# A change to a kernel

A Trainium2 kernel in raw Bass. Each change is traced through the code before it is run; then its result is given, and at the end why.

## The inputs

From the reference program:

~~~python
kernel_name = 'mk_adj_preln_d1_adj_r2_d83e45'
_drawn_inputs = setup_inputs
def setup_inputs(seed: int=0):
    np.random.seed(seed)
    _w = jnp.asarray
    def _rec_inputs():
        import jax
        import jax.numpy as jnp
        _gk = jax.random.key(seed)
        x = -0.0005207 + 1.001 * jax.random.normal(jax.random.fold_in(_gk, 1), (16, 512, 128), jnp.float32)
        _a = jax.random.bernoulli(jax.random.fold_in(_gk, 2), 0.015625, (16, 512, 512))
        _a = jnp.logical_or(_a, jnp.swapaxes(_a, -1, -2))
        _a = jnp.logical_or(_a, jnp.eye(512, dtype=bool))
        _af = _a.astype(jnp.float32)
        _af = _af * jax.random.uniform(jax.random.fold_in(_gk, 3), (16, 512, 512), jnp.float32, 0.05, 1)
        adj = _af
        return (x, adj)
    x, adj = _rec_inputs()
    def _L0_gnn_setup():
        import jax, jax.numpy as jnp
        import numpy as np
        B, N, F = (8, 512, 128)
        OUT, REL = (128, 16)
        NADJ = 7
        key = jax.random.key(seed)
        k0, k1, k2, k3, k4 = jax.random.split(key, 5)
        features = jax.random.normal(k0, (B, N, F), dtype=jnp.float32)
        A1 = jax.random.uniform(k1, (B, N, N), dtype=jnp.float32)
        A2 = jax.random.uniform(k2, (B, N, N), dtype=jnp.float32)
        W = jax.random.normal(k3, (NADJ, F + REL, OUT), dtype=jnp.float32) * 0.05
        W_edges = jnp.ones((NADJ, REL), dtype=jnp.float32)
        b = jax.random.uniform(k4, (N, OUT), dtype=jnp.float32, minval=-0.05, maxval=0.05)
        return {'features': features, 'A1': A1, 'A2': A2, 'W': W, 'W_edges': W_edges, 'b': b}
    _L0_gnn_all = _L0_gnn_setup()
    _L0_gnn_in = {k: v for k, v in _L0_gnn_all.items() if k in ('W', 'W_edges', 'b')}
    del _L0_gnn_all
    return {'x': x, 'adj': adj, 'L0_gnn_W': _L0_gnn_in['W'], 'L0_gnn_W_edges': _L0_gnn_in['W_edges'], 'L0_gnn_b': _L0_gnn_in['b']}
def setup_inputs(seed=0):
    import zlib
    import numpy as np
    out = dict(_drawn_inputs(seed))
    spreads = {'L0_gnn_W_edges': (1.0, 0.2)}
    factors = {'L0_gnn_b': 7.198}
    for name, (base, spread) in spreads.items():
        noise = np.random.default_rng([zlib.crc32(name.encode()), seed]).standard_normal(out[name].shape)
        drawn = base * np.exp(spread * noise) if base else spread * noise
        out[name] = jnp.asarray(drawn.astype(out[name].dtype))
    for name, factor in factors.items():
        out[name] = (out[name] * factor).astype(out[name].dtype)
    return out
~~~

## The kernel

This version passes the check below.

~~~python
from contextlib import ExitStack
import concourse.bass as bass
from concourse import mybir
ALU = mybir.AluOpType
ACT = mybir.ActivationFunctionType
F32 = mybir.dt.float32
F32R = mybir.dt.float32r
EPS = 1e-5
P = 128
H_RELS = (2, 5, 6)
AT_RELS = (3, 4)
A_RELS = (0, 1)
ORDER = H_RELS + AT_RELS + A_RELS
NPROD = len(ORDER)
NPB = 4
ORDER_A = A_RELS + AT_RELS
WARM_UP = 6
GROUP = 32
DVE_CHUNKS = 2
def gnn_kernel(nc: bass.Bass, x: bass.AP, xT: bass.AP, adj: bass.AP, adjT: bass.AP, W: bass.AP,
               W_edgesT: bass.AP, biasT: bass.AP, outT: bass.AP):
    B, N, F = x.shape
    R, FE, O = W.shape
    REL = FE - F
    C = N // P
    assert F == P and O == P and N == C * P and N <= 512 and C * GROUP == P and R == NPROD and B % 2 == 0 and B >= 6
    x_dram = x.rearrange("b (c p) f -> b p c f", p=P)
    adj_dram = adj.rearrange("b (c p) m -> b p c m", p=P)
    adjT_dram = adjT.rearrange("b (c p) n -> b p c n", p=P)
    with ExitStack() as ctx:
        def sb(name, shape, dt=F32):
            return ctx.enter_context(nc.sbuf_tensor(name, shape, dt))
        def pair(name, shape, dt=F32):
            return [sb(f"{name}{i}", shape, dt) for i in range(2)]
        def bank(name):
            return ctx.enter_context(nc.psum_tensor(name, [P, 512], F32))
        def sem(name):
            return ctx.enter_context(nc.semaphore(name))
        x_sb = pair("x_sb", [P, C, F])
        xT_sb = pair("xT_sb", [P, N])
        adj_sb = pair("adj_sb", [P, C, N])
        adjT_sb = pair("adjT_sb", [P, C, N])
        h = pair("h", [P, C, F])
        h_hi = pair("h_hi", [P, C, F], F32R)
        h_lo = pair("h_lo", [P, C, F], F32R)
        hT_hi = pair("hT_hi", [P, N], F32R)
        hT_lo = pair("hT_lo", [P, N], F32R)
        a_hi = pair("a_hi", [P, C, N], F32R)
        a_lo = pair("a_lo", [P, C, N], F32R)
        aT_hi = pair("aT_hi", [P, C, N], F32R)
        aT_lo = pair("aT_lo", [P, C, N], F32R)
        x_bias = pair("x_bias", [P, N])
        sums = pair("sums", [P, 2, C])
        sum_parts = pair("sum_parts", [P, C, GROUP // 4, 2, 2], F32R)
        sumsT = pair("sumsT", [P, N], F32R)
        best = pair("best", [P, N])
        o_sb = pair("o_sb", [P, N])
        stats = sb("stats", [P, C, 6])
        mean_var = sb("mean_var", [P, C, 2])
        var_eps = sb("var_eps", [P, C])
        std = sb("std", [P, C])
        rstd = sb("rstd", [P, C])
        shift = sb("shift", [P, C])
        table_load = sb("table_load", [P, 1])
        wait_carrier = sb("wait_carrier", [P, 1])
        gT_hi = sb("gT_hi", [P, N], F32R)
        gT_lo = sb("gT_lo", [P, N], F32R)
        g_hi = sb("g_hi", [P, N], F32R)
        g_lo = sb("g_lo", [P, N], F32R)
        ident = sb("ident", [P, P])
        ident_r = sb("ident_r", [P, P], F32R)
        w_sb = sb("w_sb", [P, R, O])
        w_hi = sb("w_hi", [P, R, O], F32R)
        w_lo = sb("w_lo", [P, R, O], F32R)
        w_rel = sb("w_rel", [REL, R, O])
        w_edge = sb("w_edge", [REL, R])
        bias_sb = sb("bias_sb", [P, N])
        c_col = sb("c_col", [P, R])
        c_hi = sb("c_hi", [P, R], F32R)
        c_lo = sb("c_lo", [P, R])
        c_parts = sb("c_parts", [P, 4, C, GROUP // 4, 2, 2])
        c_rows = sb("c_rows", [P, 4, O], F32R)
        bank_gT = bank("bank_gT")
        bank_g = bank("bank_g")
        bank_h = bank("bank_h")
        bank_s = bank("bank_s")
        bank_p = [bank(f"bank_p{i}") for i in range(NPB)]
        x_in = [sem(f"x_in{i}") for i in range(2)]
        xT_in = [sem(f"xT_in{i}") for i in range(2)]
        adj_in = [sem(f"adj_in{i}") for i in range(2)]
        adjT_in = [sem(f"adjT_in{i}") for i in range(2)]
        stored = [sem(f"stored{i}") for i in range(2)]
        adj0_in = [sem(f"adj0_in{c}") for c in range(C)]
        wrel_in = sem("wrel_in")
        w_in = sem("w_in")
        bias_in = sem("bias_in")
        ident_zeroed = sem("ident_zeroed")
        ident_ready = sem("ident_ready")
        w_hi_ready = sem("w_hi_ready")
        w_lo_ready = sem("w_lo_ready")
        c_psum = sem("c_psum")
        c_step = sem("c_step")
        crow_psum = sem("crow_psum")
        crow_ready = sem("crow_ready")
        stats_done = sem("stats_done")
        aggr_done = sem("aggr_done")
        vareps_ready = sem("vareps_ready")
        std_ready = sem("std_ready")
        rstd_ready = sem("rstd_ready")
        shift_ready = sem("shift_ready")
        h_ready = sem("h_ready")
        identr_ready = sem("identr_ready")
        h0hi_ready = sem("h0hi_ready")
        hhi_ready = sem("hhi_ready")
        hlo_ready = sem("hlo_ready")
        xb_ready = sem("xb_ready")
        ahi_ready = sem("ahi_ready")
        alo_dve = sem("alo_dve")
        alo_ready = sem("alo_ready")
        aThi_ready = sem("aThi_ready")
        aTlo_pool = sem("aTlo_pool")
        aTlo_dve = sem("aTlo_dve")
        hT_psum = sem("hT_psum")
        hThi_ready = sem("hThi_ready")
        hTlo_ready = sem("hTlo_ready")
        sumhi_ready = sem("sumhi_ready")
        sumlo_ready = sem("sumlo_ready")
        sumsT_psum = sem("sumsT_psum")
        sumsT_ready = sem("sumsT_ready")
        gT_psum = sem("gT_psum")
        gThi_ready = sem("gThi_ready")
        gTlo_ready = sem("gTlo_ready")
        g_psum = sem("g_psum")
        ghi_ready = sem("ghi_ready")
        glo_ready = sem("glo_ready")
        prod_psum = sem("prod_psum")
        best_begun = sem("best_begun")
        best_done = sem("best_done")
        out_ready = sem("out_ready")
        last_out_ready = sem("last_out_ready")
        NBEST = NPROD - 1
        POOL_CHUNKS = C - DVE_CHUNKS
        FIRST, LAST = 2, B - 2
        def landed(b, q, skipped=0):
            return (b - q) * 8 + 16 * (1 - skipped)
        def pipeline(engine_type, step):
            for b in range(1, FIRST):
                step(b, b % 2, False)
            with nc.Fori(FIRST // 2, LAST // 2, engines=[engine_type], hint_back_edge=True) as two:
                for q in range(2):
                    step(two * 2 + q, q, False)
            for b in range(LAST, B):
                step(b, b % 2, b == B - 1)
        block = ctx.enter_context(nc.Block())
        @block.sync
        def _(sp):
            def load(b, q):
                sp.wait_ge(h_ready, b - 1)
                sp.dma_start(x_sb[q][:, :, :], x_dram[b]).then_inc(x_in[q], 16)
                sp.wait_ge(alo_ready, (b - 1) * C - 1)
                sp.wait_ge(alo_dve, 1)
                sp.dma_start(adj_sb[q][:, :, :], adj_dram[b]).then_inc(adj_in[q], 16)
                sp.wait_ge(aTlo_pool, (b - 1) * POOL_CHUNKS)
                sp.wait_ge(aTlo_dve, (b - 1) * DVE_CHUNKS)
                sp.dma_start(adjT_sb[q][:, :, :], adjT_dram[b]).then_inc(adjT_in[q], 16)
                sp.wait_ge(xb_ready, b - 1)
                sp.dma_start(xT_sb[q][:, :], xT[b]).then_inc(xT_in[q], 16)
            def store(b, q):
                sp.wait_ge(out_ready, b + 1)
                sp.dma_start(outT[b], o_sb[q][:, :]).then_inc(stored[q], 16)
            def step(b, q, last):
                if not (isinstance(b, int) and b + 2 >= B):
                    load(b + 2, q)
                store(b - 1, 1 - q)
            sp.dma_start(x_sb[0][:, :, :], x_dram[0]).then_inc(x_in[0], 16)
            sp.dma_start(w_edge[:, :], W_edgesT).then_inc(wrel_in, 16)
            sp.dma_start(w_rel[:, :, :], W[:, F:, :].rearrange("r d o -> d r o")).then_inc(wrel_in, 16)
            for c in range(C):
                sp.dma_start(adj_sb[0][:, c, :], adj_dram[0][:, c, :]).then_inc(adj0_in[c], 16)
            sp.dma_start(w_sb[:, :, :], W[:, :F, :].rearrange("r f o -> f r o")).then_inc(w_in, 16)
            sp.dma_start(adjT_sb[0][:, :, :], adjT_dram[0]).then_inc(adjT_in[0], 16)
            sp.dma_start(x_sb[1][:, :, :], x_dram[1]).then_inc(x_in[1], 16)
            sp.dma_start(adj_sb[1][:, :, :], adj_dram[1]).then_inc(adj_in[1], 16)
            sp.dma_start(adjT_sb[1][:, :, :], adjT_dram[1]).then_inc(adjT_in[1], 16)
            sp.dma_start(bias_sb[:, :], biasT).then_inc(bias_in, 16)
            sp.dma_start(xT_sb[0][:, :], xT[0]).then_inc(xT_in[0], 16)
            sp.dma_start(xT_sb[1][:, :], xT[1]).then_inc(xT_in[1], 16)
            load(2, 0)
            pipeline(mybir.EngineType.SP, step)
            sp.wait_ge(last_out_ready, 1)
            sp.dma_start(outT[B - 1], o_sb[(B - 1) % 2][:, :]).then_inc(stored[(B - 1) % 2], 16)
            for q in range(2):
                sp.wait_ge(stored[q], 16 * (B // 2))
        @block.gpsimd
        def _(pool):
            def split_adj_lo(b, q, again):
                if again:
                    pool.wait_ge(gT_psum, b - 1)
                for c in range(C if again or b > 0 else C - 1):
                    pool.wait_ge(ahi_ready, b * C + c + 1)
                    nc.gpsimd.tensor_tensor(a_lo[q][:, c, :], adj_sb[q][:, c, :], a_hi[q][:, c, :].bitcast(F32),
                                            ALU.subtract).then_inc(alo_ready, 1)
            def split_adjT_lo(b, q, again):
                if again:
                    pool.wait_ge(g_psum, b - 1)
                for c in range(DVE_CHUNKS, C):
                    pool.wait_ge(aThi_ready, b * C + c + 1)
                    nc.gpsimd.tensor_tensor(aT_lo[q][:, c, :], adjT_sb[q][:, c, :], aT_hi[q][:, c, :].bitcast(F32),
                                            ALU.subtract).then_inc(aTlo_pool, 1)
            def add_bias(b, q, again):
                pool.wait_ge(xT_in[q], landed(b, q))
                if again:
                    pool.wait_ge(out_ready, b - 1)
                nc.gpsimd.tensor_tensor(x_bias[q][:, :], xT_sb[q][:, :], bias_sb[:, :], ALU.add).then_inc(xb_ready, 1)
            def finish(b, q, again):
                pool.wait_ge(xb_ready, b + 1)
                if again:
                    pool.wait_ge(stored[q], landed(b, q, 1))
                pool.wait_ge(best_done, (b + 1) * NBEST)
                nc.gpsimd.tensor_tensor(o_sb[q][:, :], best[q][:, :], x_bias[q][:, :], ALU.add).then_inc(out_ready, 1)
            def step(b, q, last):
                nb, nq = b + 1, 1 - q
                finish(b - 1, nq, not (isinstance(b, int) and b <= 2))
                if not last:
                    split_adj_lo(nb, nq, True)
                    add_bias(nb, nq, True)
                    split_adjT_lo(nb, nq, True)
            nc.gpsimd.memset(ident[:, :], 0.0).then_inc(ident_zeroed, 1)
            pool.wait_ge(ident_zeroed, 1)
            nc.gpsimd.affine_select(out=ident[:, :], in_=ident[:, :], compare_op=ALU.not_equal, fill=1.0,
                                    base=0, pattern=[[-1, P]], channel_multiplier=1).then_inc(ident_ready, 1)
            split_adj_lo(0, 0, False)
            split_adjT_lo(0, 0, False)
            split_adj_lo(1, 1, False)
            split_adjT_lo(1, 1, False)
            pool.wait_ge(bias_in, 16)
            add_bias(0, 0, False)
            add_bias(1, 1, False)
            pipeline(mybir.EngineType.Pool, step)
        @block.scalar
        def _(act):
            def std_of(b):
                act.wait_ge(vareps_ready, b + 1)
                nc.scalar.activation(std[:, :], var_eps[:, :], ACT.Sqrt).then_inc(std_ready, 1)
            def split_adj(b, q, chunks, again):
                for c in chunks:
                    if isinstance(b, int) and b == 0:
                        act.wait_ge(adj0_in[c], 16)
                    elif c == 0:
                        act.wait_ge(adj_in[q], landed(b, q, 1 - q))
                    if again and c == 0:
                        act.wait_ge(gT_psum, b - 1)
                        act.wait_ge(sumlo_ready, b - 1)
                    nc.scalar.activation(a_hi[q][:, c, :], adj_sb[q][:, c, :], ACT.Copy,
                                         accum_out=sums[q][:, 0, c:c + 1]).then_inc(ahi_ready, 1)
            def split_adjT(b, q, chunks, again):
                for c in chunks:
                    if c == 0:
                        act.wait_ge(adjT_in[q], landed(b, q))
                        if again:
                            act.wait_ge(g_psum, b - 1)
                    nc.scalar.activation(aT_hi[q][:, c, :], adjT_sb[q][:, c, :], ACT.Copy,
                                         accum_out=sums[q][:, 1, c:c + 1]).then_inc(aThi_ready, 1)
            def make_h(b, q, again):
                act.wait_ge(shift_ready, b + 1)
                if again:
                    act.wait_ge(hT_psum, b - 1)
                    act.wait_ge(hlo_ready, b - 1)
                for c in range(C):
                    last = nc.scalar.activation(h[q][:, c, :], x_sb[q][:, c, :], ACT.Relu,
                                                bias=shift[:, c:c + 1], scale=rstd[:, c:c + 1])
                last.then_inc(h_ready, 1)
            def split_h(b, q, again):
                act.wait_ge(h_ready, b + 1)
                if again:
                    act.wait_ge(g_psum, b - 1)
                nc.scalar.activation(h_hi[q][:, :, :], h[q][:, :, :], ACT.Copy).then_inc(hhi_ready, 1)
            def split_hT(b, q, again):
                act.wait_ge(hT_psum, b + 1)
                if again:
                    act.wait_ge(prod_psum, (b - 2) * NPROD + len(H_RELS))
                nc.scalar.activation(hT_hi[q][:, :], bank_h[:, 0:N], ACT.Copy).then_inc(hThi_ready, 1)
            def split_gT(b, first):
                act.wait_ge(gT_psum, b + 1)
                if not first:
                    act.wait_ge(prod_psum, b * NPROD - len(A_RELS))
                nc.scalar.activation(gT_hi[:, :], bank_gT[:, 0:N], ACT.Copy).then_inc(gThi_ready, 1)
            def split_g(b, first):
                act.wait_ge(g_psum, b + 1)
                if not first:
                    act.wait_ge(prod_psum, b * NPROD)
                nc.scalar.activation(g_hi[:, :], bank_g[:, 0:N], ACT.Copy).then_inc(ghi_ready, 1)
            def begin_best(b, q, again):
                r = ORDER[0]
                act.wait_ge(prod_psum, b * NPROD + 1)
                if again:
                    act.wait_ge(out_ready, b - 1)
                nc.scalar.activation(best[q][:, :], bank_p[0][:, 0:N], ACT.Identity,
                                     bias=c_col[:, r:r + 1]).then_inc(best_begun, 1)
            def copy_sumsT(b, q, again):
                act.wait_ge(sumsT_psum, b + 1)
                if again:
                    act.wait_ge(prod_psum, (b - 1) * NPROD)
                for c in range(C):
                    rows = slice(c * GROUP, (c + 1) * GROUP)
                    last = nc.scalar.activation(sumsT[q][rows, c * P:(c + 1) * P], bank_s[rows, 0:P], ACT.Copy)
                last.then_inc(sumsT_ready, 1)
            def step(b, q, last):
                nb, nq = b + 1, 1 - q
                if not last:
                    split_adj(nb, nq, range(C), True)
                    split_adjT(nb, nq, range(0, 2), True)
                    std_of(nb)
                split_gT(b, False)
                copy_sumsT(b, q, not (isinstance(b, int) and b < 2))
                begin_best(b, q, not (isinstance(b, int) and b < 2))
                if not last:
                    make_h(nb, nq, True)
                    split_h(nb, nq, True)
                    split_adjT(nb, nq, range(2, 3), True)
                split_g(b, False)
                if not last:
                    split_hT(nb, nq, True)
                    split_adjT(nb, nq, range(3, C), True)
            act.wait_ge(ident_ready, 1)
            nc.scalar.activation(table_load[:, :], ident[:, 0:1], ACT.Sqrt)
            split_adj(0, 0, range(0, 1), False)
            std_of(0)
            make_h(0, 0, False)
            split_adj(0, 0, range(1, C), False)
            split_hT(0, 0, False)
            act.wait_ge(w_in, 16)
            nc.scalar.activation(w_hi[:, :, :], w_sb[:, :, :], ACT.Copy).then_inc(w_hi_ready, 1)
            split_adjT(0, 0, range(C), False)
            split_gT(0, True)
            std_of(1)
            act.wait_ge(c_step, 1)
            begin_best(0, 0, False)
            make_h(1, 1, False)
            split_adj(1, 1, range(0, 1), False)
            split_h(1, 1, False)
            copy_sumsT(0, 0, False)
            split_g(0, True)
            split_adj(1, 1, range(1, C), False)
            split_adjT(1, 1, range(0, 1), False)
            split_hT(1, 1, False)
            split_adjT(1, 1, range(1, C), False)
            pipeline(mybir.EngineType.Activation, step)
        @block.vector
        def _(dve):
            def variance(b, q):
                dve.wait_ge(x_in[q], landed(b, q))
                for c in range(C):
                    last = nc.vector.bn_stats(stats[:, c, :], x_sb[q][:, c, :])
                last.then_inc(stats_done, 1)
                dve.wait_ge(stats_done, b + 1)
                nc.vector.memset(wait_carrier[:, :], 0.0)
                for c in range(C):
                    last = nc.vector.bn_aggr(mean_var[:, c, :], stats[:, c, :])
                last.then_inc(aggr_done, 1)
                dve.wait_ge(aggr_done, b + 1)
                nc.vector.tensor_scalar(var_eps[:, :], mean_var[:, :, 1], EPS, None, ALU.add).then_inc(vareps_ready, 1)
            def scale_and_shift(b, first):
                dve.wait_ge(std_ready, b + 1)
                if not first:
                    dve.wait_ge(h_ready, b)
                nc.vector.reciprocal(rstd[:, :], std[:, :]).then_inc(rstd_ready, 1)
                dve.wait_ge(rstd_ready, b + 1)
                nc.vector.scalar_tensor_tensor(out=shift[:, :], in0=mean_var[:, :, 0], scalar=-1.0, in1=rstd[:, :],
                                               op0=ALU.mult, op1=ALU.mult).then_inc(shift_ready, 1)
            def split_h_lo(b, q):
                dve.wait_ge(hhi_ready, b)
                nc.vector.tensor_tensor(h_lo[q][:, :, :], h[q][:, :, :], h_hi[q][:, :, :].bitcast(F32),
                                        ALU.subtract).then_inc(hlo_ready, 1)
            def split_hT_lo(b, q):
                dve.wait_ge(hThi_ready, b + 1)
                nc.vector.tensor_tensor(hT_lo[q][:, :], bank_h[:, 0:N], hT_hi[q][:, :].bitcast(F32),
                                        ALU.subtract).then_inc(hTlo_ready, 1)
            def split_adjT_lo(b, q):
                for c in range(DVE_CHUNKS):
                    dve.wait_ge(aThi_ready, b * C + c + 1)
                    nc.vector.tensor_tensor(aT_lo[q][:, c, :], adjT_sb[q][:, c, :], aT_hi[q][:, c, :].bitcast(F32),
                                            ALU.subtract).then_inc(aTlo_dve, 1)
            def split_gT_lo(b):
                dve.wait_ge(gThi_ready, b + 1)
                nc.vector.tensor_tensor(gT_lo[:, :], bank_gT[:, 0:N], gT_hi[:, :].bitcast(F32),
                                        ALU.subtract).then_inc(gTlo_ready, 1)
            def split_g_lo(b):
                dve.wait_ge(ghi_ready, b + 1)
                nc.vector.tensor_tensor(g_lo[:, :], bank_g[:, 0:N], g_hi[:, :].bitcast(F32),
                                        ALU.subtract).then_inc(glo_ready, 1)
            def split_sums(b, q, again):
                dve.wait_ge(ahi_ready, (b + 1) * C)
                dve.wait_ge(aThi_ready, (b + 1) * C)
                if again:
                    dve.wait_ge(sumsT_psum, b - 1)
                parts = sum_parts[q]
                s = sums[q][:, :, :].rearrange("p d c -> p c d")
                for copy in range(2):
                    last = nc.vector.tensor_copy(parts[:, :, copy, :, 0], s)
                last.then_inc(sumhi_ready, 1)
                dve.wait_ge(sumhi_ready, b + 1)
                for copy in range(2):
                    last = nc.vector.tensor_tensor(parts[:, :, copy, :, 1], s, parts[:, :, copy, :, 0].bitcast(F32),
                                                   ALU.subtract)
                last.then_inc(sumlo_ready, 1)
            def take_best(b, q, i):
                r = ORDER[i]
                if i == 1:
                    dve.wait_ge(best_begun, b + 1)
                else:
                    dve.wait_ge(best_done, b * NBEST + i - 1)
                dve.wait_ge(prod_psum, b * NPROD + i + 1)
                if r in H_RELS:
                    op = nc.vector.scalar_tensor_tensor(out=best[q][:, :], in0=bank_p[i % NPB][:, 0:N],
                                                        scalar=c_col[:, r:r + 1], in1=best[q][:, :],
                                                        op0=ALU.add, op1=ALU.max)
                else:
                    op = nc.vector.tensor_tensor(best[q][:, :], bank_p[i % NPB][:, 0:N], best[q][:, :], ALU.max)
                op.then_inc(best_done, 1)
            def step(b, q, last):
                nb, nq = b + 1, 1 - q
                if not last:
                    variance(nb, nq)
                    split_adjT_lo(nb, nq)
                    scale_and_shift(nb, False)
                split_gT_lo(b)
                take_best(b, q, 1)
                take_best(b, q, 2)
                if not last:
                    split_h_lo(nb, nq)
                split_g_lo(b)
                take_best(b, q, 3)
                if not last:
                    split_hT_lo(nb, nq)
                take_best(b, q, 4)
                take_best(b, q, 5)
                if not last:
                    split_sums(nb, nq, True)
                take_best(b, q, 6)
            dve.wait_ge(ident_ready, 1)
            nc.vector.tensor_copy(ident_r[:, :], ident[:, :]).then_inc(identr_ready, 1)
            nc.vector.memset(c_parts[:, :, :, :, :, :], 0.0)
            variance(0, 0)
            scale_and_shift(0, True)
            for q in range(2):
                nc.vector.memset(sum_parts[q][:, :, :, :, :].bitcast(F32), 0.0)
                nc.vector.memset(sumsT[q][:, :].bitcast(F32), 0.0)
            dve.wait_ge(c_psum, 1)
            nc.vector.tensor_copy(c_col[:, :], bank_g[:, 0:R]).then_inc(c_step, 1)
            dve.wait_ge(c_step, 1)
            nc.vector.tensor_copy(c_hi[:, :], c_col[:, :]).then_inc(c_step, 1)
            dve.wait_ge(h_ready, 1)
            nc.vector.tensor_copy(h_hi[0][:, :, :], h[0][:, :, :]).then_inc(h0hi_ready, 1)
            dve.wait_ge(h0hi_ready, 1)
            nc.vector.tensor_tensor(h_lo[0][:, :, :], h[0][:, :, :], h_hi[0][:, :, :].bitcast(F32),
                                    ALU.subtract).then_inc(hlo_ready, 1)
            dve.wait_ge(ahi_ready, C)
            nc.vector.tensor_tensor(a_lo[0][:, C - 1, :], adj_sb[0][:, C - 1, :], a_hi[0][:, C - 1, :].bitcast(F32),
                                    ALU.subtract).then_inc(alo_dve, 1)
            dve.wait_ge(c_step, 2)
            nc.vector.tensor_tensor(c_lo[:, :], c_col[:, :], c_hi[:, :].bitcast(F32), ALU.subtract).then_inc(c_step, 1)
            dve.wait_ge(c_step, 3)
            for d, rels in enumerate((A_RELS, AT_RELS)):
                for copy, part in enumerate((c_hi[:, :].bitcast(F32), c_lo[:, :])):
                    for s in range(2):
                        last = nc.vector.tensor_copy(
                            c_parts[:, 2 * d:2 * d + 2, :, copy, d, s],
                            part[:, rels[0]:rels[0] + 2].unsqueeze(2).to_broadcast([P, 2, C]))
            last.then_inc(c_step, 1)
            split_hT_lo(0, 0)
            dve.wait_ge(w_hi_ready, 1)
            nc.vector.tensor_tensor(w_lo[:, :, :], w_sb[:, :, :], w_hi[:, :, :].bitcast(F32),
                                    ALU.subtract).then_inc(w_lo_ready, 1)
            variance(1, 1)
            split_gT_lo(0)
            dve.wait_ge(crow_psum, 1)
            nc.vector.tensor_copy(c_rows[:, :, :], bank_p[NPB - 1][:, :].rearrange("k (r o) -> k r o", r=4)
                                  ).then_inc(crow_ready, 1)
            scale_and_shift(1, False)
            split_adjT_lo(0, 0)
            split_sums(0, 0, False)
            take_best(0, 0, 1)
            take_best(0, 0, 2)
            split_h_lo(1, 1)
            split_g_lo(0)
            take_best(0, 0, 3)
            take_best(0, 0, 4)
            split_hT_lo(1, 1)
            split_adjT_lo(1, 1)
            take_best(0, 0, 5)
            split_sums(1, 1, False)
            take_best(0, 0, 6)
            pipeline(mybir.EngineType.DVE, step)
            dve.wait_ge(xb_ready, B)
            dve.wait_ge(stored[(B - 1) % 2], landed(B - 1, (B - 1) % 2, 1))
            dve.wait_ge(best_done, B * NBEST)
            nc.vector.tensor_tensor(o_sb[(B - 1) % 2][:, :], best[(B - 1) % 2][:, :], x_bias[(B - 1) % 2][:, :],
                                    ALU.add).then_inc(last_out_ready, 1)
        @block.tensor
        def _(pe):
            def transpose_h(b, q, first):
                pe.wait_ge(h_ready, b + 1)
                if not first:
                    pe.wait_ge(hTlo_ready, b)
                for c in range(C):
                    last = nc.tensor.transpose(bank_h[:, c * P:(c + 1) * P], h[q][:, c, :], ident[:, :])
                last.then_inc(hT_psum, 1)
            def transpose_sums(b, q, first):
                if not first:
                    pe.wait_ge(sumsT_ready, b)
                pe.wait_ge(sumlo_ready, b + 1)
                nc.tensor.matmul(bank_s[:, 0:P], sum_parts[q][:, :, :, :, :].rearrange("p e a b c -> p (e a b c)"),
                                 ident_r[:, :], start=True, stop=True).then_inc(sumsT_psum, 1)
            def aggregate_T(b, q, first):
                pe.wait_ge(hlo_ready, b + 1)
                if not first:
                    pe.wait_ge(gTlo_ready, b)
                for c in range(C):
                    pe.wait_ge(ahi_ready, b * C + c + 1)
                    nc.tensor.matmul(bank_gT[:, 0:N], h_hi[q][:, c, :], a_hi[q][:, c, :], start=(c == 0), stop=False)
                    nc.tensor.matmul(bank_gT[:, 0:N], h_lo[q][:, c, :], a_hi[q][:, c, :], start=False, stop=False)
                for c in range(C):
                    if not first:
                        pe.wait_ge(alo_ready, b * C + c)
                    elif c < C - 1:
                        pe.wait_ge(alo_ready, c + 1)
                    else:
                        pe.wait_ge(alo_dve, 1)
                    last = nc.tensor.matmul(bank_gT[:, 0:N], h_hi[q][:, c, :], a_lo[q][:, c, :],
                                            start=False, stop=(c == C - 1))
                last.then_inc(gT_psum, 1)
            def aggregate(b, q, first):
                if not first:
                    pe.wait_ge(glo_ready, b)
                for c in range(C):
                    pe.wait_ge(aThi_ready, b * C + c + 1)
                    nc.tensor.matmul(bank_g[:, 0:N], h_hi[q][:, c, :], aT_hi[q][:, c, :], start=(c == 0), stop=False)
                    nc.tensor.matmul(bank_g[:, 0:N], h_lo[q][:, c, :], aT_hi[q][:, c, :], start=False, stop=False)
                for c in range(C):
                    if c < DVE_CHUNKS:
                        pe.wait_ge(aTlo_dve, b * DVE_CHUNKS + c + 1)
                    else:
                        pe.wait_ge(aTlo_pool, b * POOL_CHUNKS + c - DVE_CHUNKS + 1)
                    last = nc.tensor.matmul(bank_g[:, 0:N], h_hi[q][:, c, :], aT_lo[q][:, c, :],
                                            start=False, stop=(c == C - 1))
                last.then_inc(g_psum, 1)
            def product(b, q, i, first):
                r = ORDER[i]
                dst = bank_p[i % NPB][:, 0:N]
                if i == NPB:
                    pe.wait_ge(best_begun, b + 1)
                elif i > NPB:
                    pe.wait_ge(best_done, b * NBEST + i - NPB)
                elif not first:
                    pe.wait_ge(best_done, b * NBEST)
                if r in H_RELS:
                    pe.wait_ge(hTlo_ready, b + 1)
                    hi, lo = hT_hi[q], hT_lo[q]
                elif r in AT_RELS:
                    pe.wait_ge(gTlo_ready, b + 1)
                    hi, lo = gT_hi, gT_lo
                else:
                    pe.wait_ge(glo_ready, b + 1)
                    hi, lo = g_hi, g_lo
                nc.tensor.matmul(dst, w_hi[:, r, :], hi[:, :], start=True, stop=False)
                nc.tensor.matmul(dst, w_lo[:, r, :], hi[:, :], start=False, stop=False)
                last = nc.tensor.matmul(dst, w_hi[:, r, :], lo[:, :], start=False, stop=(r in H_RELS))
                if r not in H_RELS:
                    pe.wait_ge(sumsT_ready, b + 1)
                    last = nc.tensor.matmul(dst, c_rows[:, ORDER_A.index(r), :], sumsT[q][:, :],
                                            start=False, stop=True)
                last.then_inc(prod_psum, 1)
            def step(b, q, last):
                nb, nq = b + 1, 1 - q
                aggregate_T(b, q, False)
                transpose_sums(b, q, False)
                for i in range(3):
                    product(b, q, i, False)
                aggregate(b, q, False)
                if not last:
                    transpose_h(nb, nq, False)
                for i in range(3, NPROD):
                    product(b, q, i, False)
            pe.wait_ge(ident_ready, 1)
            for _ in range(WARM_UP):
                nc.tensor.matmul(bank_p[0][:, 0:P], ident[:, :], ident[:, :], start=True, stop=True)
            pe.wait_ge(wrel_in, 32)
            for r in range(R):
                last = nc.tensor.matmul(bank_g[:, r:r + 1], w_rel[:, r, :], w_edge[:, r:r + 1], start=True, stop=True)
            last.then_inc(c_psum, 1)
            for _ in range(2):
                nc.tensor.matmul(bank_p[0][:, 0:P], ident[:, :], ident[:, :], start=True, stop=True)
            transpose_h(0, 0, True)
            for _ in range(1):
                nc.tensor.matmul(bank_p[0][:, 0:P], ident[:, :], ident[:, :], start=True, stop=True)
            aggregate_T(0, 0, True)
            pe.wait_ge(c_step, 4)
            for k in range(4):
                turn = nc.tensor.transpose(bank_p[NPB - 1][:, k * P:(k + 1) * P],
                                           c_parts[:, k, :, :, :, :].rearrange("p e a b c -> p (e a b c)"),
                                           ident[:, :])
            turn.then_inc(crow_psum, 1)
            pe.wait_ge(w_lo_ready, 1)
            for i in range(3):
                product(0, 0, i, True)
            aggregate(0, 0, True)
            pe.wait_ge(identr_ready, 1)
            transpose_sums(0, 0, True)
            transpose_h(1, 1, False)
            pe.wait_ge(crow_ready, 1)
            for i in range(3, NPROD):
                product(0, 0, i, True)
            pipeline(mybir.EngineType.PE, step)
def kernel(x, adj, L0_gnn_W, L0_gnn_W_edges, L0_gnn_b):
    import numpy as np
    import concourse.bacc as bacc
    from concourse.bass_utils import run_bass_kernel_spmd
    batch, nodes, features = x.shape
    given = {
        "x": np.ascontiguousarray(x),
        "xT": np.ascontiguousarray(np.transpose(x, (0, 2, 1))),
        "adj": np.ascontiguousarray(adj),
        "adjT": np.ascontiguousarray(np.transpose(adj, (0, 2, 1))),
        "W": np.ascontiguousarray(L0_gnn_W),
        "W_edgesT": np.ascontiguousarray(np.transpose(L0_gnn_W_edges)),
        "biasT": np.ascontiguousarray(np.transpose(L0_gnn_b)),
    }
    nc = bacc.Bacc("TRN2", target_bir_lowering=False, num_devices=1)
    arrays, args = {}, []
    for name, a in given.items():
        arrays[f"in_{name}_dram"] = a
        args.append(nc.dram_tensor(f"in_{name}_dram", a.shape, mybir.dt.from_np(a.dtype), kind="ExternalInput").ap())
    args.append(nc.dram_tensor("out_0_dram", (batch, features, nodes), F32, kind="ExternalOutput").ap())
    gnn_kernel(nc, *args)
    r = run_bass_kernel_spmd(nc, [arrays], core_ids=[0])
    return np.ascontiguousarray(np.transpose(r.results[0]["out_0_dram"], (0, 2, 1)))
~~~

## The check

Each version is built for the chip and then run in the instruction-level simulator with its race detector on. The run must end, and the outputs must be finite and agree with the reference within bounds. A version can fail by a data race, a semaphore race, a deadlock, NaN or inf, wrong values, a read of memory that it has not written, or a refusal by the build. The simulator fills memory that was never written with NaN and refuses most reads of bytes that still belong to an earlier tile.

## Change 1, to the kernel above

~~~diff
--- before.py
+++ after.py
@@ -85,19 +85,24 @@
         bank_h = bank("bank_h")
         bank_s = bank("bank_s")
         bank_p = [bank(f"bank_p{i}") for i in range(NPB)]
+        x0_in = [sem(f"x0_in{i}") for i in range(2)]
         x_in = [sem(f"x_in{i}") for i in range(2)]
         xT_in = [sem(f"xT_in{i}") for i in range(2)]
         adj_in = [sem(f"adj_in{i}") for i in range(2)]
         adjT_in = [sem(f"adjT_in{i}") for i in range(2)]
         stored = [sem(f"stored{i}") for i in range(2)]
         adj0_in = [sem(f"adj0_in{c}") for c in range(C)]
+        adjT0_in = [sem(f"adjT0_in{c}") for c in range(C)]
         wrel_in = sem("wrel_in")
-        w_in = sem("w_in")
+        wh_in = sem("wh_in")
+        wa_in = sem("wa_in")
         bias_in = sem("bias_in")
         ident_zeroed = sem("ident_zeroed")
         ident_ready = sem("ident_ready")
+        parts_zeroed = sem("parts_zeroed")
         w_hi_ready = sem("w_hi_ready")
-        w_lo_ready = sem("w_lo_ready")
+        wh_lo_ready = sem("wh_lo_ready")
+        wa_lo_ready = sem("wa_lo_ready")
         c_psum = sem("c_psum")
         c_step = sem("c_step")
         crow_psum = sem("crow_psum")
@@ -110,6 +115,8 @@
         shift_ready = sem("shift_ready")
         h_ready = sem("h_ready")
         identr_ready = sem("identr_ready")
+        h0_scaled = sem("h0_scaled")
+        h0_ready = sem("h0_ready")
         h0hi_ready = sem("h0hi_ready")
         hhi_ready = sem("hhi_ready")
         hlo_ready = sem("hlo_ready")
@@ -139,6 +146,8 @@
         out_ready = sem("out_ready")
         last_out_ready = sem("last_out_ready")
         NBEST = NPROD - 1
+        NH = len(H_RELS)
+        HALF = C // 2
         POOL_CHUNKS = C - DVE_CHUNKS
         FIRST, LAST = 2, B - 2
         def landed(b, q, skipped=0):
@@ -172,13 +181,20 @@
                 if not (isinstance(b, int) and b + 2 >= B):
                     load(b + 2, q)
                 store(b - 1, 1 - q)
-            sp.dma_start(x_sb[0][:, :, :], x_dram[0]).then_inc(x_in[0], 16)
+            for i in range(2):
+                half = slice(i * C // 2, (i + 1) * C // 2)
+                sp.dma_start(x_sb[0][:, half, :], x_dram[0][:, half, :]).then_inc(x0_in[i], 16)
             sp.dma_start(w_edge[:, :], W_edgesT).then_inc(wrel_in, 16)
             sp.dma_start(w_rel[:, :, :], W[:, F:, :].rearrange("r d o -> d r o")).then_inc(wrel_in, 16)
             for c in range(C):
                 sp.dma_start(adj_sb[0][:, c, :], adj_dram[0][:, c, :]).then_inc(adj0_in[c], 16)
-            sp.dma_start(w_sb[:, :, :], W[:, :F, :].rearrange("r f o -> f r o")).then_inc(w_in, 16)
-            sp.dma_start(adjT_sb[0][:, :, :], adjT_dram[0]).then_inc(adjT_in[0], 16)
+            w_dram = W[:, :F, :].rearrange("r f o -> f r o")
+            sp.dma_start(w_sb[:, 0:1, :], w_dram[:, 2:3, :]).then_inc(wh_in, 16)
+            sp.dma_start(w_sb[:, 1:3, :], w_dram[:, 5:7, :]).then_inc(wh_in, 16)
+            for c in range(C):
+                sp.dma_start(adjT_sb[0][:, c, :], adjT_dram[0][:, c, :]).then_inc(adjT0_in[c], 16)
+            sp.dma_start(w_sb[:, 3:5, :], w_dram[:, 3:5, :]).then_inc(wa_in, 16)
+            sp.dma_start(w_sb[:, 5:7, :], w_dram[:, 0:2, :]).then_inc(wa_in, 16)
             sp.dma_start(x_sb[1][:, :, :], x_dram[1]).then_inc(x_in[1], 16)
             sp.dma_start(adj_sb[1][:, :, :], adj_dram[1]).then_inc(adj_in[1], 16)
             sp.dma_start(adjT_sb[1][:, :, :], adjT_dram[1]).then_inc(adjT_in[1], 16)
@@ -229,8 +245,15 @@
             pool.wait_ge(ident_zeroed, 1)
             nc.gpsimd.affine_select(out=ident[:, :], in_=ident[:, :], compare_op=ALU.not_equal, fill=1.0,
                                     base=0, pattern=[[-1, P]], channel_multiplier=1).then_inc(ident_ready, 1)
+            for q in range(2):
+                nc.gpsimd.memset(sum_parts[q][:, :, :, :, :].bitcast(F32), 0.0)
+                last = nc.gpsimd.memset(sumsT[q][:, :].bitcast(F32), 0.0)
+            last.then_inc(parts_zeroed, 1)
             split_adj_lo(0, 0, False)
             split_adjT_lo(0, 0, False)
+            pool.wait_ge(w_hi_ready, 2)
+            nc.gpsimd.tensor_tensor(w_lo[:, NH:, :], w_sb[:, NH:, :], w_hi[:, NH:, :].bitcast(F32),
+                                    ALU.subtract).then_inc(wa_lo_ready, 1)
             split_adj_lo(1, 1, False)
             split_adjT_lo(1, 1, False)
             pool.wait_ge(bias_in, 16)
@@ -255,8 +278,10 @@
                                          accum_out=sums[q][:, 0, c:c + 1]).then_inc(ahi_ready, 1)
             def split_adjT(b, q, chunks, again):
                 for c in chunks:
-                    if c == 0:
-                        act.wait_ge(adjT_in[q], landed(b, q))
+                    if isinstance(b, int) and b == 0:
+                        act.wait_ge(adjT0_in[c], 16)
+                    elif c == 0:
+                        act.wait_ge(adjT_in[q], landed(b, q, 1 - q))
                         if again:
                             act.wait_ge(g_psum, b - 1)
                     nc.scalar.activation(aT_hi[q][:, c, :], adjT_sb[q][:, c, :], ACT.Copy,
@@ -317,41 +342,52 @@
                 if not last:
                     make_h(nb, nq, True)
                     split_h(nb, nq, True)
+                split_g(b, False)
+                if not last:
                     split_adjT(nb, nq, range(2, 3), True)
-                split_g(b, False)
-                if not last:
                     split_hT(nb, nq, True)
                     split_adjT(nb, nq, range(3, C), True)
             act.wait_ge(ident_ready, 1)
             nc.scalar.activation(table_load[:, :], ident[:, 0:1], ACT.Sqrt)
+            std_of(0)
             split_adj(0, 0, range(0, 1), False)
-            std_of(0)
-            make_h(0, 0, False)
+            act.wait_ge(shift_ready, 1)
+            for c in range(HALF):
+                last = nc.scalar.activation(h[0][:, c, :], x_sb[0][:, c, :], ACT.Relu,
+                                            bias=shift[:, c:c + 1], scale=rstd[:, c:c + 1])
+            last.then_inc(h_ready, 1)
             split_adj(0, 0, range(1, C), False)
             split_hT(0, 0, False)
-            act.wait_ge(w_in, 16)
-            nc.scalar.activation(w_hi[:, :, :], w_sb[:, :, :], ACT.Copy).then_inc(w_hi_ready, 1)
+            act.wait_ge(wh_in, 32)
+            nc.scalar.activation(w_hi[:, :NH, :], w_sb[:, :NH, :], ACT.Copy).then_inc(w_hi_ready, 1)
             split_adjT(0, 0, range(C), False)
             split_gT(0, True)
+            act.wait_ge(wa_in, 32)
+            nc.scalar.activation(w_hi[:, NH:, :], w_sb[:, NH:, :], ACT.Copy).then_inc(w_hi_ready, 1)
             std_of(1)
             act.wait_ge(c_step, 1)
             begin_best(0, 0, False)
             make_h(1, 1, False)
+            split_h(1, 1, False)
             split_adj(1, 1, range(0, 1), False)
-            split_h(1, 1, False)
             copy_sumsT(0, 0, False)
             split_g(0, True)
             split_adj(1, 1, range(1, C), False)
-            split_adjT(1, 1, range(0, 1), False)
             split_hT(1, 1, False)
-            split_adjT(1, 1, range(1, C), False)
+            split_adjT(1, 1, range(C), False)
             pipeline(mybir.EngineType.Activation, step)
         @block.vector
         def _(dve):
             def variance(b, q):
-                dve.wait_ge(x_in[q], landed(b, q))
-                for c in range(C):
-                    last = nc.vector.bn_stats(stats[:, c, :], x_sb[q][:, c, :])
+                if isinstance(b, int) and b == 0:
+                    for c in range(C):
+                        if c % HALF == 0:
+                            dve.wait_ge(x0_in[c // HALF], 16)
+                        last = nc.vector.bn_stats(stats[:, c, :], x_sb[0][:, c, :])
+                else:
+                    dve.wait_ge(x_in[q], landed(b, q, 1 - q))
+                    for c in range(C):
+                        last = nc.vector.bn_stats(stats[:, c, :], x_sb[q][:, c, :])
                 last.then_inc(stats_done, 1)
                 dve.wait_ge(stats_done, b + 1)
                 nc.vector.memset(wait_carrier[:, :], 0.0)
@@ -443,23 +479,33 @@
             nc.vector.memset(c_parts[:, :, :, :, :, :], 0.0)
             variance(0, 0)
             scale_and_shift(0, True)
-            for q in range(2):
-                nc.vector.memset(sum_parts[q][:, :, :, :, :].bitcast(F32), 0.0)
-                nc.vector.memset(sumsT[q][:, :].bitcast(F32), 0.0)
+            dve.wait_ge(shift_ready, 1)
+            for c in range(HALF, C):
+                last = nc.vector.tensor_scalar(h[0][:, c, :], x_sb[0][:, c, :], rstd[:, c:c + 1], shift[:, c:c + 1],
+                                               ALU.mult, ALU.add)
+            last.then_inc(h0_scaled, 1)
+            dve.wait_ge(h0_scaled, 1)
+            nc.vector.tensor_scalar(h[0][:, HALF:, :], h[0][:, HALF:, :], 0.0, None, ALU.max).then_inc(h0_ready, 1)
+            dve.wait_ge(h_ready, 1)
+            nc.vector.tensor_copy(h_hi[0][:, :HALF, :], h[0][:, :HALF, :])
+            dve.wait_ge(h0_ready, 1)
+            nc.vector.tensor_copy(h_hi[0][:, HALF:, :], h[0][:, HALF:, :]).then_inc(h0hi_ready, 1)
+            dve.wait_ge(h0hi_ready, 1)
+            nc.vector.tensor_tensor(h_lo[0][:, :, :], h[0][:, :, :], h_hi[0][:, :, :].bitcast(F32),
+                                    ALU.subtract).then_inc(hlo_ready, 1)
             dve.wait_ge(c_psum, 1)
             nc.vector.tensor_copy(c_col[:, :], bank_g[:, 0:R]).then_inc(c_step, 1)
             dve.wait_ge(c_step, 1)
             nc.vector.tensor_copy(c_hi[:, :], c_col[:, :]).then_inc(c_step, 1)
-            dve.wait_ge(h_ready, 1)
-            nc.vector.tensor_copy(h_hi[0][:, :, :], h[0][:, :, :]).then_inc(h0hi_ready, 1)
-            dve.wait_ge(h0hi_ready, 1)
-            nc.vector.tensor_tensor(h_lo[0][:, :, :], h[0][:, :, :], h_hi[0][:, :, :].bitcast(F32),
-                                    ALU.subtract).then_inc(hlo_ready, 1)
+            dve.wait_ge(c_step, 2)
+            nc.vector.tensor_tensor(c_lo[:, :], c_col[:, :], c_hi[:, :].bitcast(F32), ALU.subtract).then_inc(c_step, 1)
             dve.wait_ge(ahi_ready, C)
             nc.vector.tensor_tensor(a_lo[0][:, C - 1, :], adj_sb[0][:, C - 1, :], a_hi[0][:, C - 1, :].bitcast(F32),
                                     ALU.subtract).then_inc(alo_dve, 1)
-            dve.wait_ge(c_step, 2)
-            nc.vector.tensor_tensor(c_lo[:, :], c_col[:, :], c_hi[:, :].bitcast(F32), ALU.subtract).then_inc(c_step, 1)
+            split_hT_lo(0, 0)
+            dve.wait_ge(w_hi_ready, 1)
+            nc.vector.tensor_tensor(w_lo[:, :NH, :], w_sb[:, :NH, :], w_hi[:, :NH, :].bitcast(F32),
+                                    ALU.subtract).then_inc(wh_lo_ready, 1)
             dve.wait_ge(c_step, 3)
             for d, rels in enumerate((A_RELS, AT_RELS)):
                 for copy, part in enumerate((c_hi[:, :].bitcast(F32), c_lo[:, :])):
@@ -468,25 +514,22 @@
                             c_parts[:, 2 * d:2 * d + 2, :, copy, d, s],
                             part[:, rels[0]:rels[0] + 2].unsqueeze(2).to_broadcast([P, 2, C]))
             last.then_inc(c_step, 1)
-            split_hT_lo(0, 0)
-            dve.wait_ge(w_hi_ready, 1)
-            nc.vector.tensor_tensor(w_lo[:, :, :], w_sb[:, :, :], w_hi[:, :, :].bitcast(F32),
-                                    ALU.subtract).then_inc(w_lo_ready, 1)
+            split_adjT_lo(0, 0)
+            split_gT_lo(0)
             variance(1, 1)
-            split_gT_lo(0)
+            scale_and_shift(1, False)
             dve.wait_ge(crow_psum, 1)
             nc.vector.tensor_copy(c_rows[:, :, :], bank_p[NPB - 1][:, :].rearrange("k (r o) -> k r o", r=4)
                                   ).then_inc(crow_ready, 1)
-            scale_and_shift(1, False)
-            split_adjT_lo(0, 0)
+            dve.wait_ge(parts_zeroed, 1)
             split_sums(0, 0, False)
             take_best(0, 0, 1)
             take_best(0, 0, 2)
             split_h_lo(1, 1)
             split_g_lo(0)
             take_best(0, 0, 3)
+            split_hT_lo(1, 1)
             take_best(0, 0, 4)
-            split_hT_lo(1, 1)
             split_adjT_lo(1, 1)
             take_best(0, 0, 5)
             split_sums(1, 1, False)
@@ -501,7 +544,9 @@
         def _(pe):
             def transpose_h(b, q, first):
                 pe.wait_ge(h_ready, b + 1)
-                if not first:
+                if first:
+                    pe.wait_ge(h0_ready, 1)
+                else:
                     pe.wait_ge(hTlo_ready, b)
                 for c in range(C):
                     last = nc.tensor.transpose(bank_h[:, c * P:(c + 1) * P], h[q][:, c, :], ident[:, :])
@@ -563,9 +608,9 @@
                 else:
                     pe.wait_ge(glo_ready, b + 1)
                     hi, lo = g_hi, g_lo
-                nc.tensor.matmul(dst, w_hi[:, r, :], hi[:, :], start=True, stop=False)
-                nc.tensor.matmul(dst, w_lo[:, r, :], hi[:, :], start=False, stop=False)
-                last = nc.tensor.matmul(dst, w_hi[:, r, :], lo[:, :], start=False, stop=(r in H_RELS))
+                nc.tensor.matmul(dst, w_hi[:, i, :], hi[:, :], start=True, stop=False)
+                nc.tensor.matmul(dst, w_lo[:, i, :], hi[:, :], start=False, stop=False)
+                last = nc.tensor.matmul(dst, w_hi[:, i, :], lo[:, :], start=False, stop=(r in H_RELS))
                 if r not in H_RELS:
                     pe.wait_ge(sumsT_ready, b + 1)
                     last = nc.tensor.matmul(dst, c_rows[:, ORDER_A.index(r), :], sumsT[q][:, :],
@@ -595,21 +640,22 @@
             for _ in range(1):
                 nc.tensor.matmul(bank_p[0][:, 0:P], ident[:, :], ident[:, :], start=True, stop=True)
             aggregate_T(0, 0, True)
+            pe.wait_ge(wh_lo_ready, 1)
+            for i in range(NH):
+                product(0, 0, i, True)
             pe.wait_ge(c_step, 4)
             for k in range(4):
                 turn = nc.tensor.transpose(bank_p[NPB - 1][:, k * P:(k + 1) * P],
                                            c_parts[:, k, :, :, :, :].rearrange("p e a b c -> p (e a b c)"),
                                            ident[:, :])
             turn.then_inc(crow_psum, 1)
-            pe.wait_ge(w_lo_ready, 1)
-            for i in range(3):
-                product(0, 0, i, True)
             aggregate(0, 0, True)
             pe.wait_ge(identr_ready, 1)
             transpose_sums(0, 0, True)
             transpose_h(1, 1, False)
+            pe.wait_ge(wa_lo_ready, 1)
             pe.wait_ge(crow_ready, 1)
-            for i in range(3, NPROD):
+            for i in range(NH, NPROD):
                 product(0, 0, i, True)
             pipeline(mybir.EngineType.PE, step)
 def kernel(x, adj, L0_gnn_W, L0_gnn_W_edges, L0_gnn_b):
~~~

### Trace

1. The diff, hunk by hunk.
 - Semaphores: `x0_in`, `adjT0_in`, `wh_in`, `wa_in`, `parts_zeroed`, `wh_lo_ready`, `wa_lo_ready`, `h0_scaled`, `h0_ready` are added; `w_in` and `w_lo_ready` go. Constants NH = 3 and HALF = 2 appear.
 - SP: x of batch 0 arrives in two halves, adjT of batch 0 in four chunks, and W in four pieces, permuted to ORDER.
 - Pool: memsets of `sum_parts` and `sumsT`, and the low part of W slots 3..6.
 - ACT: new counts for `adjT_in`, a half `make_h(0)`, W split in two, several reorderings.
 - DVE: `variance` for batch 0 by halves, chunks 2 and 3 of `h[0]` computed here, a new prologue order.
 - PE: `transpose_h` waits on `h0_ready`; products index W by `i`; crow transposes follow the first products.

2. Do the counts on `x_in[0]` and `adjT_in[0]` still fit? Batch 0 no longer increments either. `landed(b, q, 1 - q)` gives 8b for q = 0: 16 at b = 2 and 32 at b = 4, and the first increment to slot 0 now comes from `load(2, 0)`. For q = 1 it gives 16 at b = 1 and 32 at b = 3. These match one 16 per load. Batch 0 waits for `x0_in[0]` before chunk 0, for `x0_in[1]` before chunk 2, and for `adjT0_in[c]` per chunk. The counts close.

3. Is W permuted consistently? Slot 0 receives relation 2, slots 1 and 2 receive 5 and 6, slots 3 and 4 receive 3 and 4, slots 5 and 6 receive 0 and 1. ORDER is 2, 5, 6, 3, 4, 0, 1, so `w_hi[:, i, :]` is the right relation. `c_col` remains indexed by `r` and `c_rows` by `ORDER_A`, neither of which was permuted. Two DMAs share `wh_in`, but the wait is for 32, their full sum; `wa_in` is the same. Both close.

4. Who writes the low parts of W before use? DVE writes slots 0..2 after `w_hi_ready` 1 and raises `wh_lo_ready`, which PE awaits before products 0..2. Pool writes slots 3..6 after `w_hi_ready` 2 and raises `wa_lo_ready`, awaited before products 3..6. Operands are in SBUF, which Pool may use. Later products follow on PE's own queue.

5. Can the moved memsets collide with their users? `split_sums(0, ...)` comes after `dve.wait_ge(parts_zeroed, 1)`. `copy_sumsT` on ACT waits for `sumsT_psum`, which PE raises after `sumlo_ready`, which DVE raises after `parts_zeroed`. The zeroes therefore precede ACT's diagonal blocks. Only the last of four Pool memsets increments; each Q7 core serves the same partitions of each in turn, and the Trainium skill's GPSIMD reference has completion require all eight cores. That closes.

6. Chunks 2 and 3 of `h[0]` on DVE. `dve.wait_ge(shift_ready, 1)` covers `rstd` and `shift`, both [P, 1] fp32 scalars. `h0_scaled` separates the scaling from the in-place max, and `h0_ready` separates the max from the `h_hi` copy and from PE's transposes. The first `h_hi` half waits for `h_ready`, ACT's half. `h_lo` waits for `h0hi_ready`. The values and their order inside the batch are right.

7. What did `h_ready` = 1 mean to its other waiters? Before the change it came after ACT had read all four chunks of `x_sb[0]`. Now it comes after `for c in range(HALF)` only, so it covers chunks 0 and 1.
 - `scale_and_shift(1, False)` waits `h_ready` 1 and overwrites `rstd`. Its other reader, the new DVE scaling, is earlier on the same engine and was awaited through `h0_scaled`. That is fine.
 - SP's `load(2, 0)` executes `sp.wait_ge(h_ready, b - 1)`, that is, a wait for 1, and then `sp.dma_start(x_sb[q][:, :, :], x_dram[b])` into all four chunks of `x_sb[0]`.

8. Is DVE's read of `x_sb[0][:, 2:4, :]` ordered before that DMA? The read is `nc.vector.tensor_scalar(h[0][:, c, :], x_sb[0][:, c, :], ...)` for c = 2, 3. Its completion is published by `h0_scaled` and, later, `h0_ready`. SP waits on neither. All the SP lines before `load(2, 0)` are DMA issues with no wait. ACT's increment of `h_ready` depends on `shift_ready`, raised by DVE before the two scalings, plus ACT's own earlier work, `std_of(0)` and `split_adj` chunk 0. No path leads from the scaling to `h_ready`. DVE and ACT both start on `shift_ready` 1 and run independently.

9. Could any other edge cover it? `bn_stats` is covered, since it precedes `shift_ready`. The alo waits in `load` stand after the x DMA's issue, so they do not hold it. In practice DVE probably finishes soon and the DMA takes about 2 µs, so the values may well come out right. However, engines are independent and synchronise only through semaphores, as the Trainium skill's architecture page states. The read and the write remain unordered, and a race detector that follows semaphores sees them on each run. `load(3, 1)` waits `h_ready` 2, raised by the full `make_h(1)`, so only batch 2's load is affected.

10. PSUM in the prologue. `bank_g` holds c until DVE copies it and raises `c_step`; PE waits for `c_step` 4 before `aggregate(0)`. The crow transposes use bank_p3, products 0..2 use banks 0..2, and `crow_ready` precedes product 3. No conflict appears.

11. Is there a waiting cycle? DVE reaches `alo_dve` after `hlo_ready`, so `aggregate_T(0)` completes; ACT's `split_gT(0)` follows and then `w_hi_ready` 2. `std_of(1)` lets DVE finish `scale_and_shift(1)`. Products 0..2 need only `hTlo_ready` and `wh_lo_ready`, both earlier on DVE than the crow wait. `sumlo_ready` follows `crow_psum`, which PE raises before `aggregate(0)`. `split_hT_lo(1, 1)` needs ACT's `split_hT(1)`, which needs `transpose_h(1)`, placed before product 3. Everything advances. The loop's move of `split_g` ahead of `split_adjT` chunk 2 closes no cycle.

12. Weighing: counts, permutation, banks and progress hold. The single fault is that `h_ready` 1 no longer covers the DVE readers of `x_sb[0]` chunks 2 and 3, while `load(2, 0)` overwrites them on that signal alone. It is unordered on every schedule and is met in the prologue. The forecast is a data race; the remaining doubt is whether the detector judges by actual overlap.

Verdict before the run: it fails with a data race (chance of passing: 8 in 100).

### Result

The version failed with a data race.

~~~text
RaceCondition: Single-core race (core 0)
WRITE(x_sb0) without proper synchronization with prior op READ(x_sb0) which is DVE instruction #15, but this WRITE is only synchronized with DVE instructions through #14. The current op is SDMA packets on HWDGE queue of SP (qSPDynamicHW) engines 0,1,2,3,4,5,6,7,8,9,10,11,12,13,14,15 (#22 on engine 0).
Prior Instruction I-674 : DVE TensorScalarPtr wait:S[shift_ready]>=1 out=[dt.float32@h0_set+256:[[512, 128], [1, 128]]] in=[dt.float32@x_sb0_set+256:[[512, 128], [1, 128]], dt.float32@rstd_set+2:[[4, 128], [1, 1]], dt.float32@shift_set+2:[[4, 128], [1, 1]]] op0=AluOpType.mult reverse0=False op1=AluOpType.add reverse1=False apply_transpose=False is_tensor_scalar_addr=False is_scalar_tensor_tensor=False is_tensor_tensor_scan=False negate_second_output=False 
Current Instruction I-75 :  SP DMACopy wait:S[h_ready]>=1 out=[dt.float32@x_sb0_set:[[512, 128], [128, 4], [1, 128]]] in=[dt.float32@in_x_dram_set+131072:[[128, 128], [16384, 4], [1, 128]]] queue=qSPDynamicHW mode=Copy oob_is_err=True cce_op=AluOpType.bypass single_packet=False ant_dge_precooked=True  update:S[x_in0]+=16
~~~

## Trying a fix

Steps 7 to 9 found this fault: DVE instruction #15 is the first scaling of the `range(HALF, C)` loop, at offset 256 of `x_sb0`, while I-75, the x load in `load(2, 0)`, waits only for `h_ready` 1. `h0_scaled` 1, raised by the later scaling, covers both reads.

~~~diff
--- before.py
+++ after.py
@@ -202,4 +202,5 @@
             sp.dma_start(xT_sb[0][:, :], xT[0]).then_inc(xT_in[0], 16)
             sp.dma_start(xT_sb[1][:, :], xT[1]).then_inc(xT_in[1], 16)
+            sp.wait_ge(h0_scaled, 1)
             load(2, 0)
             pipeline(mybir.EngineType.SP, step)
~~~

SP now issues the batch 2 load after both DVE scalings as well as ACT's half. `h0_scaled` is raised once and both its waits ask for 1. The scalings need only x of batch 0, `rstd` and `shift`, whose DMAs stand before this wait, so no cycle forms. Later loads of slot 0 follow a full `make_h`. The remaining risk is a second ordering fault among the many prologue moves that this race hid; the recounted waits show none. Chance of passing: 88 in 100.

The patched version passed the check.

The patched version passed, which confirms the forecast; it was not run on a chip. The added `sp.wait_ge(h0_scaled, 1)` cures the fault: `load(2, 0)` can no longer start on ACT's half alone. It gives up only the start of that load, and of the SP work queued behind it, before both DVE scalings end. Every part of the change stays. The same wait inside `load`, before the x DMA, would also do.

## Why change 1 failed

The rule that decides the case is in the message: a DMA's write must be synchronized with every prior compute read, here DVE's, of the bytes that it overwrites. The Trainium skill's architecture page calls unsynchronised concurrent access to the same memory a real hazard.

Before the change `make_h` on ACT read all four chunks of `x_sb[0]` before it raised `h_ready`, which protected the load. A chip could be harmed, since nothing orders DMA and DVE there; whether the load's bytes land before the scalings read theirs depends on timing, and no chip was run.

The trace in hindsight. The forecast before the run was right. Steps 7 and 8 decided it, and both hold against the message. The counts in step 2 and the W order in step 3 hold when recounted. Step 9's remark that DVE "probably finishes soon" was a timing guess, and no run settles it. Step 12's doubt, whether the detector "judges by actual overlap", is answered by the message, which objects to missing synchronization. The patched version, which adds only the wait, shows that no second fault fails the check.

To carry over. When part of an engine's reads of a buffer moves to another engine, list every wait on the old engine's semaphore that permits an overwrite of that buffer, and check that each such overwrite of the moved bytes is also ordered after the new reader, by a wait of its own or through other waits.
